# Start-up of the one-hot lookup path: which PSUM banks the id spreads and first lookups use, and when the later spreads run

A Trainium2 kernel in raw Bass, reviewed for correctness before it was run.

## The reference

~~~python
import numpy as np
import jax
import jax.numpy as jnp
def _softmax(x, axis=-1):
    return jax.nn.softmax(x, axis=axis)
def _gelu(x):
    return jax.nn.gelu(x, approximate=True)
def _silu(x):
    return jax.nn.silu(x)
def _sigmoid(x):
    return jax.nn.sigmoid(x)
def _layernorm(x, axis=-1, eps=1e-05):
    m = jnp.mean(x, axis=axis, keepdims=True)
    v = jnp.var(x, axis=axis, keepdims=True)
    return (x - m) / jnp.sqrt(v + eps)
def _scatter_add(tgt, idx, src, axis=0):
    return tgt.at[idx].add(src)
def _segment_sum(src, seg, n):
    return jax.ops.segment_sum(src, seg, n)
kernel_name = 'mk_dlrm_tower_d1_rec_r8_b8615d'
def setup_inputs(seed: int=0):
    np.random.seed(seed)
    _w = jnp.asarray
    def _rec_inputs():
        import jax
        import jax.numpy as jnp
        _tk = jax.random.key(seed)
        ids = jnp.stack([jax.random.randint(jax.random.fold_in(_tk, 200 + f), (2048,), 0, v, jnp.int32) for f, v in enumerate([1250, 12500, 1250, 12500, 125000, 1250, 1000, 1250, 12500, 1250, 12500, 12500, 1250, 12500, 1000, 12500, 12500, 1000, 1250, 1250, 1000, 1000, 1250, 1250, 1250, 1250])], axis=1)
        tbl_0 = 0.05 * jax.random.normal(jax.random.fold_in(_tk, 500 + 0), (1250, 128), jnp.float32)
        tbl_1 = 0.05 * jax.random.normal(jax.random.fold_in(_tk, 500 + 1), (12500, 128), jnp.float32)
        tbl_2 = 0.05 * jax.random.normal(jax.random.fold_in(_tk, 500 + 2), (1250, 128), jnp.float32)
        tbl_3 = 0.05 * jax.random.normal(jax.random.fold_in(_tk, 500 + 3), (12500, 128), jnp.float32)
        tbl_4 = 0.05 * jax.random.normal(jax.random.fold_in(_tk, 500 + 4), (125000, 128), jnp.float32)
        tbl_5 = 0.05 * jax.random.normal(jax.random.fold_in(_tk, 500 + 5), (1250, 128), jnp.float32)
        tbl_6 = 0.05 * jax.random.normal(jax.random.fold_in(_tk, 500 + 6), (1000, 128), jnp.float32)
        tbl_7 = 0.05 * jax.random.normal(jax.random.fold_in(_tk, 500 + 7), (1250, 128), jnp.float32)
        tbl_8 = 0.05 * jax.random.normal(jax.random.fold_in(_tk, 500 + 8), (12500, 128), jnp.float32)
        tbl_9 = 0.05 * jax.random.normal(jax.random.fold_in(_tk, 500 + 9), (1250, 128), jnp.float32)
        tbl_10 = 0.05 * jax.random.normal(jax.random.fold_in(_tk, 500 + 10), (12500, 128), jnp.float32)
        tbl_11 = 0.05 * jax.random.normal(jax.random.fold_in(_tk, 500 + 11), (12500, 128), jnp.float32)
        tbl_12 = 0.05 * jax.random.normal(jax.random.fold_in(_tk, 500 + 12), (1250, 128), jnp.float32)
        tbl_13 = 0.05 * jax.random.normal(jax.random.fold_in(_tk, 500 + 13), (12500, 128), jnp.float32)
        tbl_14 = 0.05 * jax.random.normal(jax.random.fold_in(_tk, 500 + 14), (1000, 128), jnp.float32)
        tbl_15 = 0.05 * jax.random.normal(jax.random.fold_in(_tk, 500 + 15), (12500, 128), jnp.float32)
        tbl_16 = 0.05 * jax.random.normal(jax.random.fold_in(_tk, 500 + 16), (12500, 128), jnp.float32)
        tbl_17 = 0.05 * jax.random.normal(jax.random.fold_in(_tk, 500 + 17), (1000, 128), jnp.float32)
        tbl_18 = 0.05 * jax.random.normal(jax.random.fold_in(_tk, 500 + 18), (1250, 128), jnp.float32)
        tbl_19 = 0.05 * jax.random.normal(jax.random.fold_in(_tk, 500 + 19), (1250, 128), jnp.float32)
        tbl_20 = 0.05 * jax.random.normal(jax.random.fold_in(_tk, 500 + 20), (1000, 128), jnp.float32)
        tbl_21 = 0.05 * jax.random.normal(jax.random.fold_in(_tk, 500 + 21), (1000, 128), jnp.float32)
        tbl_22 = 0.05 * jax.random.normal(jax.random.fold_in(_tk, 500 + 22), (1250, 128), jnp.float32)
        tbl_23 = 0.05 * jax.random.normal(jax.random.fold_in(_tk, 500 + 23), (1250, 128), jnp.float32)
        tbl_24 = 0.05 * jax.random.normal(jax.random.fold_in(_tk, 500 + 24), (1250, 128), jnp.float32)
        tbl_25 = 0.05 * jax.random.normal(jax.random.fold_in(_tk, 500 + 25), (1250, 128), jnp.float32)
        _rk = jax.random.fold_in(_tk, 7)
        r_bottom_output = -0.000520686 + 1.00062 * jax.random.normal(jax.random.fold_in(_rk, 101), (2048, 128), jnp.float32)
        W_top1 = 0.0456912 * jax.random.normal(jax.random.fold_in(_tk, 801), (479, 512), jnp.float32)
        W_top2 = 0.0441942 * jax.random.normal(jax.random.fold_in(_tk, 802), (512, 256), jnp.float32)
        W_top3 = 0.0625 * jax.random.normal(jax.random.fold_in(_tk, 803), (256, 1), jnp.float32)
        b_top1 = jnp.zeros((512,), jnp.float32)
        b_top2 = jnp.zeros((256,), jnp.float32)
        return (r_bottom_output, ids, tbl_0, tbl_1, tbl_2, tbl_3, tbl_4, tbl_5, tbl_6, tbl_7, tbl_8, tbl_9, tbl_10, tbl_11, tbl_12, tbl_13, tbl_14, tbl_15, tbl_16, tbl_17, tbl_18, tbl_19, tbl_20, tbl_21, tbl_22, tbl_23, tbl_24, tbl_25, W_top1, b_top1, W_top2, b_top2, W_top3)
    r_bottom_output, ids, tbl_0, tbl_1, tbl_2, tbl_3, tbl_4, tbl_5, tbl_6, tbl_7, tbl_8, tbl_9, tbl_10, tbl_11, tbl_12, tbl_13, tbl_14, tbl_15, tbl_16, tbl_17, tbl_18, tbl_19, tbl_20, tbl_21, tbl_22, tbl_23, tbl_24, tbl_25, W_top1, b_top1, W_top2, b_top2, W_top3 = _rec_inputs()
    def _L0_rec_setup():
        import jax, jax.numpy as jnp
        import numpy as np
        NUM_FEATURES = 27
        _TRIU_I, _TRIU_J = np.triu_indices(NUM_FEATURES, k=1)
        key = jax.random.key(seed)
        k1, k2 = jax.random.split(key)
        bottom_output = jax.random.normal(k1, (2048, 128), dtype=jnp.float32)
        embeddings = jax.random.normal(k2, (2048, 26, 128), dtype=jnp.float32)
        return {'bottom_output': bottom_output, 'embeddings': embeddings}
    _L0_rec_all = _L0_rec_setup()
    _L0_rec_in = {k: v for k, v in _L0_rec_all.items() if k in ()}
    del _L0_rec_all
    return {'r_bottom_output': r_bottom_output, 'ids': ids, 'tbl_0': tbl_0, 'tbl_1': tbl_1, 'tbl_2': tbl_2, 'tbl_3': tbl_3, 'tbl_4': tbl_4, 'tbl_5': tbl_5, 'tbl_6': tbl_6, 'tbl_7': tbl_7, 'tbl_8': tbl_8, 'tbl_9': tbl_9, 'tbl_10': tbl_10, 'tbl_11': tbl_11, 'tbl_12': tbl_12, 'tbl_13': tbl_13, 'tbl_14': tbl_14, 'tbl_15': tbl_15, 'tbl_16': tbl_16, 'tbl_17': tbl_17, 'tbl_18': tbl_18, 'tbl_19': tbl_19, 'tbl_20': tbl_20, 'tbl_21': tbl_21, 'tbl_22': tbl_22, 'tbl_23': tbl_23, 'tbl_24': tbl_24, 'tbl_25': tbl_25, 'W_top1': W_top1, 'b_top1': b_top1, 'W_top2': W_top2, 'b_top2': b_top2, 'W_top3': W_top3}
def reference(r_bottom_output, ids, tbl_0, tbl_1, tbl_2, tbl_3, tbl_4, tbl_5, tbl_6, tbl_7, tbl_8, tbl_9, tbl_10, tbl_11, tbl_12, tbl_13, tbl_14, tbl_15, tbl_16, tbl_17, tbl_18, tbl_19, tbl_20, tbl_21, tbl_22, tbl_23, tbl_24, tbl_25, W_top1, b_top1, W_top2, b_top2, W_top3):
    import jax
    import jax.numpy as jnp
    def _L0_rec_ref(bottom_output, embeddings):
        import jax, jax.numpy as jnp
        import numpy as np
        NUM_FEATURES = 27
        _TRIU_I, _TRIU_J = np.triu_indices(NUM_FEATURES, k=1)
        all_emb = jnp.concatenate([bottom_output[:, None, :], embeddings], axis=1)
        gram = jnp.einsum('bfd,bgd->bfg', all_emb, all_emb)
        return gram[:, _TRIU_I, _TRIU_J]
    e = jnp.stack([tbl_0[ids[:, 0]], tbl_1[ids[:, 1]], tbl_2[ids[:, 2]], tbl_3[ids[:, 3]], tbl_4[ids[:, 4]], tbl_5[ids[:, 5]], tbl_6[ids[:, 6]], tbl_7[ids[:, 7]], tbl_8[ids[:, 8]], tbl_9[ids[:, 9]], tbl_10[ids[:, 10]], tbl_11[ids[:, 11]], tbl_12[ids[:, 12]], tbl_13[ids[:, 13]], tbl_14[ids[:, 14]], tbl_15[ids[:, 15]], tbl_16[ids[:, 16]], tbl_17[ids[:, 17]], tbl_18[ids[:, 18]], tbl_19[ids[:, 19]], tbl_20[ids[:, 20]], tbl_21[ids[:, 21]], tbl_22[ids[:, 22]], tbl_23[ids[:, 23]], tbl_24[ids[:, 24]], tbl_25[ids[:, 25]]], axis=1)
    z = _L0_rec_ref(r_bottom_output, e)
    z = z.reshape(z.shape[0], -1)
    h = jnp.concatenate([z, r_bottom_output], axis=1)
    h = jnp.maximum(h @ W_top1 + b_top1, 0.0)
    h = jnp.maximum(h @ W_top2 + b_top2, 0.0)
    y = h @ W_top3
    return y
_drawn_inputs = setup_inputs
def setup_inputs(seed=0):
    import zlib
    import numpy as np
    out = dict(_drawn_inputs(seed))
    spreads = {'b_top1': (0.0, 0.1), 'b_top2': (0.0, 0.1)}
    factors = {}
    for name, (base, spread) in spreads.items():
        noise = np.random.default_rng([zlib.crc32(name.encode()), seed]).standard_normal(out[name].shape)
        drawn = base * np.exp(spread * noise) if base else spread * noise
        out[name] = jnp.asarray(drawn.astype(out[name].dtype))
    for name, factor in factors.items():
        out[name] = (out[name] * factor).astype(out[name].dtype)
    return out
~~~

## The kernel before

This version passed the check below.

~~~python
import concourse.bass as bass
from concourse import mybir
from contextlib import ExitStack
P = 128
BATCH = 2048
TILES = BATCH // P
D = 128
TABLES = 26
SLOTS = TABLES + 1
PAD = 32
GRP = P // 4
NG = SLOTS - 1
N1, N2 = 512, 256
C1 = N1 // P
PAIRS = SLOTS * (SLOTS - 1) // 2
HALF = SLOTS // 2
CHUNKS = [min(P, PAIRS - P * c) for c in range(-(-PAIRS // P))]
ROUND = 4
GROUPS_PER_STEP = 8
GRAM_STEPS = GRP // GROUPS_PER_STEP
ROWS = 3 * PAD + SLOTS
PAIR = 2 * P
PARTS = 3
def pair_row(f, g):
    return f * SLOTS - f * (f + 1) // 2 + g - f - 1
def w1_pieces():
    runs = [(NG * (HALF - r) - HALF + r, NG - r, pair_row(r, r + 1)) for r in range(HALF + 1)]
    runs += [(NG * (HALF - r) - HALF, r, pair_row(NG - r, NG - r + 1)) for r in range(1, HALF)]
    pieces = []
    for at, count, row in runs:
        while count:
            inside = min(count, P - at % P)
            pieces.append((at // P, at % P, inside, row))
            at, count, row = at + inside, count - inside, row + inside
    return pieces
def rounds_of(slots):
    runs = []
    for k in slots:
        if runs and runs[-1][-1] == k - 1 and len(runs[-1]) < ROUND:
            runs[-1].append(k)
        else:
            runs.append([k])
    rounds = []
    for run in runs:
        if rounds and sum(map(len, rounds[-1])) + len(run) <= ROUND:
            rounds[-1].append(run)
        else:
            rounds.append([run])
    return rounds
def build(nc, bottom, ids, tables, w1, b1, w2, b2, w3, out):
    fp32, bf16, fp16, i16 = mybir.dt.float32, mybir.dt.bfloat16, mybir.dt.float16, mybir.dt.int16
    ALU = mybir.AluOpType
    ACT = mybir.ActivationFunctionType
    hot_rows = min(tbl.shape[0] for tbl in tables)
    hot = [f for f in range(TABLES) if tables[f].shape[0] == hot_rows]
    HOT = len(hot)
    HC = -(-hot_rows // P)
    HP = hot_rows // HC
    assert HC * HP == hot_rows and hot_rows <= 2048
    hot_slots = rounds_of([1 + f for f in hot])
    rounds = rounds_of([k for k in range(SLOTS) if k - 1 not in hot])
    ROUNDS = len(rounds)
    COLUMNS = SLOTS - HOT
    per_bank = ((ROUNDS + 1) // 2, ROUNDS // 2)
    first_column = [sum(len(run) for rnd in rounds[:r] for run in rnd) for r in range(ROUNDS)]
    hot_buffer = [u % 2 if u < HOT - 1 or HOT % 2 == 0 else 2 for u in range(HOT)]
    hot_buffers = max(hot_buffer) + 1
    first_buffer = [u % hot_buffers for u in range(HOT)]
    bottom_v = bottom.rearrange("(p t) d -> p t d", t=TILES)
    ids_v = ids.rearrange("(p t) f -> p t f", t=TILES)
    with ExitStack() as ctx:
        def sb(name, shape, dt=fp32):
            return ctx.enter_context(nc.sbuf_tensor(name, shape, dt))
        def ps(name, shape, dt=fp32):
            return ctx.enter_context(nc.psum_tensor(name, shape, dt))
        def sem(name):
            return ctx.enter_context(nc.semaphore(name))
        ident = sb("ident", [P, P])
        ident_bf = sb("ident_bf", [P, P], bf16)
        ident_fp16 = sb("ident_fp16", [P, P], fp16)
        ids_all = sb("ids_all", [P, TILES, TABLES], mybir.dt.int32)
        ids_hot = sb("ids_hot", [P, HOT, TILES], fp16)
        ids_wide = sb("ids_wide", [P, HOT, BATCH], fp16)
        row_number = sb("row_number", [P, HC], fp16)
        row_wide = sb("row_wide", [P, HC, PAIR], fp16)
        tab_parts = sb("tab_parts", [HP, HOT, PARTS, HC * D], bf16)
        onehot = [sb(f"onehot{k}", [HP, HC, PAIR], bf16) for k in range(hot_buffers)]
        hotT = sb("hotT", [P, HOT, BATCH])
        tab = [hotT[0:HP, u, BATCH - HC * D:BATCH] for u in range(HOT)]
        idx = [sb(f"idx{s}", [P, TABLES], mybir.dt.int32) for s in range(2)]
        X = [sb(f"X{s}", [P, COLUMNS, D]) for s in range(2)]
        XT = [sb(f"XT{s}", [P, P, PAD]) for s in range(2)]
        gram_sb = sb("gram_sb", [P, NG, GRP])
        Z = sb("Z", [P, NG, PAD])
        folded = sb("folded", [P, HALF + 1, NG])
        fill_mask = sb("fill_mask", [P, HALF - 1, HALF - 1])
        ZT = sb("ZT", [P, len(CHUNKS), P])
        bottomT = [sb(f"bottomT{s}", [P, P]) for s in range(2)]
        XT16 = [x[:].rearrange("d p f -> d (p f)").bitcast(i16).rearrange("d (p c) -> d p c", p=P) for x in XT]
        w1_sb = sb("w1_sb", [P, len(CHUNKS) + 1, N1])
        w2_sb = sb("w2_sb", [P, C1, N2])
        b1_sb = sb("b1_sb", [P, C1])
        b2_sb = sb("b2_sb", [P, N2])
        w3_sb = sb("w3_sb", [P, N2])
        h1T = sb("h1T", [P, C1, P])
        h2 = sb("h2", [P, N2])
        prod = sb("prod", [P, N2])
        ysum = sb("ysum", [P, 1])
        y = sb("y", [P, TILES])
        xt_ps = [ps(f"xt_ps{k}", [P, 2 * ROUND, P], bf16) for k in range(2)]
        gram_ps = ps("gram_ps", [P, 2, 512])
        hot_ps = ps("hot_ps", [P, PAIR])
        zt_ps = ps("zt_ps", [P, len(CHUNKS), P])
        h2_ps = zt_ps[:, 0:2, :].rearrange("p c n -> p (c n)")
        h1_ps = [ps(f"h1_ps{k}", [P, 512]) for k in range(2)]
        ids_in = [sem(f"ids_in{s}") for s in range(2)]
        bottom_in = [sem(f"bottom_in{s}") for s in range(2)]
        gathered = [[sem(f"gathered{s}_{r}") for r in range(ROUNDS)] for s in range(2)]
        mask_ones = sem("mask_ones")
        mask_ready = sem("mask_ready")
        folded_high = sem("folded_high")
        folded_all = sem("folded_all")
        bottomt_moved = sem("bottomt_moved")
        ident_zero = sem("ident_zero")
        ident_ready = sem("ident_ready")
        pads_zero = sem("pads_zero")
        w1_in = sem("w1_in")
        w2_in = sem("w2_in")
        vecs_in = sem("vecs_in")
        xt_full = [sem(f"xt_full{k}") for k in range(2)]
        xt_moved = [sem(f"xt_moved{k}") for k in range(2)]
        gram_full = sem("gram_full")
        gram_dve = sem("gram_dve")
        gram_act = sem("gram_act")
        z_ready = sem("z_ready")
        zt_full = sem("zt_full")
        zt_moved = sem("zt_moved")
        h1_full = sem("h1_full")
        h1_moved = sem("h1_moved")
        h2_full = sem("h2_full")
        h2_moved = sem("h2_moved")
        prod_done = sem("prod_done")
        y_ready = sem("y_ready")
        y_out = sem("y_out")
        all_ids_in = sem("all_ids_in")
        ids_hot_ready = sem("ids_hot_ready")
        idents_cast = sem("idents_cast")
        rows_counted = sem("rows_counted")
        rows_wide = sem("rows_wide")
        tab_in = [sem(f"tab_in{u}") for u in range(HOT)]
        tab_cast = [sem(f"tab_cast{k}") for k in range(2)]
        tab_rest = sem("tab_rest")
        tab_last = sem("tab_last")
        wide_full = sem("wide_full")
        wide_moved = sem("wide_moved")
        onehot_ready = sem("onehot_ready")
        hot_full = sem("hot_full")
        hot_moved = sem("hot_moved")
        hot_steps = sem("hot_steps")
        hot_placed = sem("hot_placed")
        load_steps = sem("load_steps")
        gather_steps = sem("gather_steps")
        fold_steps = sem("fold_steps")
        block = ctx.enter_context(nc.Block())
        def slots_of(r):
            return [k for run in rounds[r] for k in run]
        def tables_of(r):
            return [k - 1 for k in slots_of(r) if k > 0]
        moves = [sum(len(rounds[r]) for r in range(k, ROUNDS, 2)) for k in range(2)]
        hot_moves, u0 = [], 0
        for rnd in hot_slots:
            for run in rnd:
                hot_moves.append((u0, run))
                u0 += len(run)
        def moves_before(r):
            return sum(len(rounds[q]) for q in range(r % 2, r, 2))
        def wait(eng, s, value):
            if not (isinstance(value, int) and value <= 0):
                eng.wait_ge(s, value)
        def pipeline(eng, step):
            last = TILES // 2 - 1
            step(0, 0, 0, False, True)
            step(1, 0, 1, True, True)
            with eng.Fori(1, last) as n:
                step(2 * n, n, 0, True, True)
                step(2 * n + 1, n, 1, True, True)
            step(2 * last, last, 0, True, False)
            step(2 * last + 1, last, 1, True, False)
        SPREADS = HOT * TILES // 4
        spread_banks = [gram_ps[:, 0, :], gram_ps[:, 1, :], h1_ps[0][:], h1_ps[1][:]]
        def spreads(u):
            return HOT + u * (SPREADS - HOT) // HOT
        def buffer_of(m, u):
            return onehot[(first_buffer if isinstance(m, int) and m == 0 else hot_buffer)[u]]
        def late_lookup(t, s):
            return s == 0 and not (isinstance(t, int) and t == 0)
        @block.sync
        def _(sp):
            def load_tile(t, s):
                wait(sp, xt_full[1], per_bank[1] * (t - 1))
                sp.sem_inc(load_steps, 1)
                sp.dma_start(idx[s][:], ids_v[:, t, :]).then_inc(ids_in[s], 16)
                sp.dma_start(X[s][:, 0, :], bottom_v[:, t, :]).then_inc(bottom_in[s], 16)
            load_tile(0, 0)
            sp.dma_start(ids_all[:], ids_v).then_inc(all_ids_in, 16)
            for u, f in enumerate(hot):
                sp.dma_start(tab[u], tables[f].rearrange("(p c) d -> p (c d)", p=HP)).then_inc(tab_in[u], 16)
            load_tile(1, 1)
            for c, row, count, w_row in w1_pieces():
                sp.dma_start(w1_sb[row:row + count, c, :], w1[w_row:w_row + count, :]).then_inc(w1_in, 16)
            sp.dma_start(w1_sb[:, len(CHUNKS), :], w1[PAIRS:PAIRS + D, :]).then_inc(w1_in, 16)
            sp.dma_start(w2_sb[:], w2.rearrange("(c p) n -> p c n", c=C1)).then_inc(w2_in, 16)
            for c in range(C1):
                sp.dma_start(b1_sb[:, c:c + 1], b1[P * c:P * (c + 1)].rearrange("(p o) -> p o", o=1)
                             ).then_inc(vecs_in, 16)
            sp.dma_start(b2_sb[:], b2.rearrange("(o n) -> o n", o=1).to_broadcast([P, N2])).then_inc(vecs_in, 16)
            sp.dma_start(w3_sb[:], w3.rearrange("n o -> o n").to_broadcast([P, N2])).then_inc(vecs_in, 16)
            with sp.Fori(1, TILES // 2) as n:
                load_tile(2 * n, 0)
                load_tile(2 * n + 1, 1)
            sp.wait_ge(y_ready, TILES)
            sp.dma_start(out.rearrange("(p t) o -> p (t o)", t=TILES), y[:]).then_inc(y_out, 16)
            sp.wait_ge(y_out, 16)
        w1_loads = 1 + len(w1_pieces())
        @block.gpsimd
        def _(pool):
            def gather(t, n, s):
                pool.wait_ge(ids_in[s], 16 * (n + 1))
                wait(pool, xt_full[1], per_bank[1] * (t - 1))
                pool.sem_inc(gather_steps, 1)
                for r in range(ROUNDS):
                    for f in tables_of(r):
                        column = first_column[r] + slots_of(r).index(1 + f)
                        pool.indirect_dma_start(X[s][:, column, :], None, tables[f],
                                                bass.IndirectOffsetOnAxis(idx[s][:, f:f + 1], 0)
                                                ).then_inc(gathered[s][r], 16)
            pool.memset(ident[:], 0.0).then_inc(ident_zero, 1)
            pool.wait_ge(ident_zero, 1)
            pool.affine_select(out=ident[:], in_=ident[:], compare_op=ALU.not_equal, fill=1.0, base=0,
                               pattern=[[-1, P]], channel_multiplier=1).then_inc(ident_ready, 1)
            pool.memset(fill_mask[:], 1.0).then_inc(mask_ones, 1)
            pool.wait_ge(mask_ones, 1)
            pool.affine_select(out=fill_mask[:], in_=fill_mask[:], compare_op=ALU.is_ge, fill=0.0,
                               base=HALF - 2, pattern=[[-1, HALF - 1], [-1, HALF - 1]], channel_multiplier=0).then_inc(mask_ready, 1)
            pool.iota(row_number[:], pattern=[[1, HC]], base=0, channel_multiplier=HC,
                      allow_small_or_imprecise_dtypes=True).then_inc(rows_counted, 1)
            gather(0, 0, 0)
            gather(1, 0, 1)
            with pool.Fori(1, TILES // 2) as n:
                gather(2 * n, n, 0)
                gather(2 * n + 1, n, 1)
        @block.tensor
        def _(pe):
            def spread_ids(k_from, k_to):
                for k in range(k_from, k_to):
                    u, four = k % HOT, k // HOT
                    wait(pe, wide_moved, k - 3)
                    for j in range(4):
                        t = 4 * four + j
                        mm = pe.matmul(spread_banks[k % 4][:, P * j:P * (j + 1)],
                                       ids_hot[:, u, t:t + 1].to_broadcast([P, P]), ident_fp16[:],
                                       start=True, stop=True)
                    mm.then_inc(wide_full, 1)
            def lookup(m, u, part_from, part_to):
                if part_from == 0:
                    pe.wait_ge(onehot_ready, HOT * m + u + 1)
                    wait(pe, hot_moved, HOT * m + u)
                for k in range(part_from, part_to):
                    part, c = k // HC, k % HC
                    mm = pe.matmul(hot_ps[:], tab_parts[:, u, part, D * c:D * (c + 1)],
                                   buffer_of(m, u)[:, c, :], start=(k == 0), stop=(k == PARTS * HC - 1))
                if part_to == PARTS * HC:
                    mm.then_inc(hot_full, 1)
            def lookup_segment(m, j):
                half = PARTS * HC // 2
                lookup(m, j // 2, half * (j % 2), half * (j % 2 + 1))
            def transposes(t, n, s, r):
                k = r % 2
                if r == 0:
                    pe.wait_ge(bottom_in[s], 16 * (n + 1))
                pe.wait_ge(gathered[s][r], 16 * len(tables_of(r)) * (n + 1))
                wait(pe, xt_moved[k], moves[k] * t + moves_before(r))
                for j in range(len(slots_of(r))):
                    halves = X[s][:, first_column[r] + j, :].bitcast(bf16).rearrange("p (d h) -> p h d", h=2)
                    for h in range(2):
                        mm = pe.transpose(xt_ps[k][:, 2 * j + h, :], halves[:, h, :], ident_bf[:])
                mm.then_inc(xt_full[k], 1)
            def gram(t, s, r):
                if r == 0:
                    pe.wait_ge(xt_moved[0], moves[0] * (t + 1))
                    pe.wait_ge(xt_moved[1], moves[1] * (t + 1))
                    pe.wait_ge(hot_placed, len(hot_moves) * (t + 1))
                for b in range(2):
                    half = 2 * GRAM_STEPS * t + 2 * r + b
                    wait(pe, gram_dve, half - 1)
                    wait(pe, gram_act, half - 1)
                    for k in range(GROUPS_PER_STEP // 2):
                        grp = GROUPS_PER_STEP * r + GROUPS_PER_STEP // 2 * b + k
                        four = XT[s][:, 4 * grp:4 * (grp + 1), :]
                        mm = pe.matmul(gram_ps[0:ROWS, b, k * 4 * NG:(k + 1) * 4 * NG],
                                       four.rearrange("d q f -> d (q f)")[:, 0:ROWS], four[:, :, 1:SLOTS],
                                       start=True, stop=True)
                    mm.then_inc(gram_full, 1)
            def z_transposes(t):
                pe.wait_ge(folded_all, t + 1)
                wait(pe, h2_moved, t)
                pairs = folded[:].rearrange("p r c -> p (r c)")[:, HALF:HALF + PAIRS]
                for c, k in enumerate(CHUNKS):
                    mm = pe.transpose(zt_ps[0:k, c, :], pairs[:, P * c:P * c + k], ident[:])
                mm.then_inc(zt_full, 1)
            def layer1(t, s, c_from, c_to):
                if c_from == 0:
                    pe.wait_ge(w1_in, 16 * w1_loads)
                    pe.wait_ge(bottomt_moved, t + 1)
                    pe.wait_ge(zt_moved, t + 1)
                    wait(pe, h1_moved, C1 * t)
                for c in range(c_from, c_to):
                    outputs = slice(P * c, P * (c + 1))
                    h1_out = h1_ps[c // 2][:, P * (c % 2):P * (c % 2 + 1)]
                    for j, k in enumerate(CHUNKS):
                        pe.matmul(h1_out, w1_sb[0:k, j, outputs], ZT[0:k, j, :], start=(j == 0), stop=False)
                    pe.matmul(h1_out, w1_sb[:, len(CHUNKS), outputs], bottomT[s][:], start=False,
                              stop=True).then_inc(h1_full, 1)
            def layer2(t):
                pe.wait_ge(w2_in, 16)
                for c in range(C1):
                    pe.wait_ge(h1_moved, C1 * t + c + 1)
                    mm = pe.matmul(h2_ps[:, 0:N2], h1T[:, c, :], w2_sb[:, c, :], start=(c == 0), stop=(c == C1 - 1))
                mm.then_inc(h2_full, 1)
            def step(t, n, s, mlp, lookups):
                segments = iter(range(4) if s == 0 else range(4, 2 * HOT - 1))
                last = s == 1 and not lookups
                def segment():
                    if lookups:
                        lookup_segment(n + 1, next(segments))
                first = isinstance(t, int) and t == 0
                if not first:
                    transposes(t, n, s, 0)
                    transposes(t, n, s, 1)
                if late_lookup(t, s):
                    lookup_segment(n, 2 * HOT - 1)
                if s == 1:
                    segment()
                if mlp:
                    z_transposes(t - 1)
                if not first:
                    transposes(t, n, s, 2)
                    transposes(t, n, s, 3)
                if mlp:
                    layer1(t - 1, 1 - s, 0, C1 // 2)
                if not first:
                    transposes(t, n, s, 4)
                    transposes(t, n, s, 5)
                if mlp:
                    layer1(t - 1, 1 - s, C1 // 2, C1)
                segment()
                gram(t, s, 0)
                if mlp and not last:
                    layer2(t - 1)
                gram(t, s, 1)
                segment()
                gram(t, s, 2)
                segment()
                gram(t, s, 3)
                segment()
                if last:
                    layer2(t - 1)
            assert ROUNDS == 6 and GRAM_STEPS == 4 and HOT == 5
            pe.wait_ge(idents_cast, 2)
            pe.wait_ge(ids_hot_ready, HOT)
            pe.wait_ge(pads_zero, 3)
            spread_ids(0, HOT)
            for u in range(HOT):
                pe.wait_ge(tab_cast[0], u + 1)
                pe.wait_ge(tab_cast[1], u + 1)
                pe.wait_ge(tab_last, u + 1)
                lookup(0, u, 0, PARTS * HC)
                if u < HOT - 1:
                    transposes(0, 0, 0, u)
                spread_ids(spreads(u), spreads(u + 1))
            transposes(0, 0, 0, 4)
            transposes(0, 0, 0, 5)
            pe.wait_ge(ident_ready, 1)
            pe.wait_ge(wide_moved, SPREADS)
            pipeline(pe, step)
            z_transposes(TILES - 1)
            layer1(TILES - 1, 1, 0, C1)
            layer2(TILES - 1)
        def move_xt(eng, copy, t, n, s, r):
            k = r % 2
            eng.wait_ge(xt_full[k], per_bank[k] * t + r // 2 + 1)
            wait(eng, gram_full, 2 * GRAM_STEPS * (t - 1))
            j = 0
            for run in rounds[r]:
                m = len(run)
                dst = XT16[s][:, :, 2 * run[0]:2 * (run[0] + m)].rearrange("d (grp q) c -> d c q grp", q=4)
                src = xt_ps[k][:, 2 * j:2 * (j + m), :].bitcast(i16).rearrange("d c (q grp) -> d c q grp", q=4)
                copy(dst, src).then_inc(xt_moved[k], 1)
                j += m
        def move_gram(eng, copy, t, r, quadrants, done, fine):
            for first, banks in ((0, 1), (1, 1)) if fine else ((0, 2),):
                eng.wait_ge(gram_full, 2 * GRAM_STEPS * t + 2 * r + first + banks)
                wait(eng, z_ready, t)
                for q in quadrants:
                    rows = slice(PAD * q, PAD * (q + 1))
                    src = gram_ps[rows, first:first + banks, 0:16 * NG].rearrange("p b (m n) -> p b m n", n=4 * NG)
                    group = GROUPS_PER_STEP * r + GROUPS_PER_STEP // 2 * first
                    dst = gram_sb[rows, :, group:group + GROUPS_PER_STEP // 2 * banks]
                    last = copy(dst.rearrange("p g (b m) -> p b m g", b=banks), src[:, :, :, NG * q:NG * (q + 1)])
                last.then_inc(done, banks)
        @block.vector
        def _(dve):
            copy = nc.vector.tensor_copy
            def z_blocks(t):
                dve.wait_ge(gram_dve, 2 * GRAM_STEPS * (t + 1))
                dve.wait_ge(gram_act, 2 * GRAM_STEPS * (t + 1))
                wait(dve, folded_all, t)
                dve.transpose(Z[:].rearrange("p g f -> p (g f)"),
                              gram_sb[:].rearrange("p g r -> p (g r)")).then_inc(z_ready, 1)
                dve.wait_ge(z_ready, t + 1)
                wait(dve, zt_full, t)
                dve.tensor_copy(folded[:], Z[:, :, HALF::-1].rearrange("p g f -> p f g")).then_inc(folded_high, 1)
                dve.wait_ge(folded_high, t + 1)
                dve.sem_inc(fold_steps, 1)
                first = PAD * (HALF - 1) + HALF + 1 + PAD + 1
                low = Z[:].rearrange("p g f -> p (g f)")[:, first:first + (PAD + 1) * (HALF - 1)]
                dve.copy_predicated(folded[:, 1:HALF, 0:HALF - 1], fill_mask[:].bitcast(mybir.dt.int32),
                                    low.rearrange("p (r c) -> p r c", c=PAD + 1)[:, :, 0:HALF - 1]
                                    ).then_inc(folded_all, 1)
            def one_hot(m, u):
                wait(dve, wide_moved, u + 1 if isinstance(m, int) and m == 0 else SPREADS)
                if isinstance(m, int) and m == 0:
                    wait(dve, hot_full, u + 1 - hot_buffers)
                elif u == 0 and isinstance(m, int) and m == 1:
                    dve.wait_ge(hot_full, HOT)
                else:
                    before = [v for v in range(u) if hot_buffer[v] == hot_buffer[u]]
                    if before:
                        dve.wait_ge(hot_full, HOT * m + before[-1] + 1)
                    else:
                        last = max(v for v in range(HOT) if hot_buffer[v] == hot_buffer[u])
                        wait(dve, hot_full, HOT * (m - 1) + last + 1)
                ids_of = ids_wide[0:HP, u:u + 1, bass.ds(PAIR * m, PAIR)]
                dve.tensor_tensor(buffer_of(m, u)[:], ids_of.to_broadcast([HP, HC, PAIR]),
                                  row_wide[0:HP], ALU.is_equal).then_inc(onehot_ready, 1)
            def move_zt(t):
                dve.wait_ge(zt_full, t + 1)
                wait(dve, h1_full, C1 * t)
                dve.tensor_copy(ZT[:], zt_ps[:]).then_inc(zt_moved, 1)
            def layer3(t):
                dve.wait_ge(h2_full, t + 1)
                wait(dve, prod_done, t)
                dve.tensor_tensor(h2[:], h2_ps[:, 0:N2], b2_sb[:], ALU.add).then_inc(h2_moved, 1)
                dve.wait_ge(h2_moved, t + 1)
                wait(dve, y_ready, t)
                dve.scalar_tensor_tensor(prod[:], h2[:], 0.0, w3_sb[:], ALU.max, ALU.mult,
                                         accum_out=ysum[:]).then_inc(prod_done, 1)
                dve.wait_ge(prod_done, t + 1)
                dve.tensor_copy(y[:, bass.ds(t, 1)], ysum[:]).then_inc(y_ready, 1)
            def step(t, n, s, mlp, lookups):
                if lookups and s == 0:
                    one_hot(n + 1, 0)
                if mlp:
                    move_zt(t - 1)
                if not (isinstance(t, int) and t == 0):
                    move_xt(dve, copy, t, n, s, 2)
                    move_xt(dve, copy, t, n, s, 4)
                if lookups:
                    one_hot(n + 1, (1, 3)[s])
                move_gram(dve, copy, t, 0, (0, 1), gram_dve, not lookups)
                last = s == 1 and not lookups
                if mlp and not last:
                    layer3(t - 1)
                move_gram(dve, copy, t, 1, (0, 1), gram_dve, not lookups)
                if lookups and s == 1:
                    one_hot(n + 1, 4)
                move_gram(dve, copy, t, 2, (0, 1), gram_dve, not lookups)
                if lookups and s == 0:
                    one_hot(n + 1, 2)
                move_gram(dve, copy, t, 3, (0, 1), gram_dve, not lookups)
                z_blocks(t)
                if last:
                    layer3(t - 1)
            for s in range(2):
                dve.memset(XT[s][:, :, SLOTS:PAD], 0.0).then_inc(pads_zero, 1)
            dve.memset(zt_ps[:], 0.0).then_inc(pads_zero, 1)
            dve.wait_ge(ident_ready, 1)
            dve.tensor_copy(ident_fp16[:], ident[:]).then_inc(idents_cast, 1)
            dve.tensor_copy(ident_bf[:], ident[:]).then_inc(idents_cast, 1)
            dve.wait_ge(rows_counted, 1)
            dve.tensor_copy(row_wide[:], row_number[:].rearrange("p (c o) -> p c o", o=1
                                                                 ).to_broadcast([P, HC, PAIR])).then_inc(rows_wide, 1)
            dve.wait_ge(all_ids_in, 16)
            for u, f in enumerate(hot):
                dve.tensor_copy(ids_hot[:, u, :], ids_all[:, :, f]).then_inc(ids_hot_ready, 1)
            dve.wait_ge(rows_wide, 1)
            def after_part0(u):
                dve.wait_ge(tab_cast[0], u + 1)
                dve.tensor_tensor(tab[u], tab[u], tab_parts[:, u, 0, :], ALU.subtract).then_inc(tab_rest, 1)
            after_part0(0)
            for u in range(HOT):
                if u + 1 < HOT:
                    after_part0(u + 1)
                dve.wait_ge(tab_cast[1], u + 1)
                dve.tensor_tensor(tab_parts[:, u, 2, :], tab[u], tab_parts[:, u, 1, :],
                                  ALU.subtract).then_inc(tab_last, 1)
                if u < 3:
                    one_hot(0, u)
            one_hot(0, 3)
            move_xt(dve, copy, 0, 0, 0, 2)
            one_hot(0, 4)
            move_xt(dve, copy, 0, 0, 0, 4)
            dve.wait_ge(mask_ready, 1)
            dve.wait_ge(vecs_in, 16 * (C1 + 2))
            pipeline(dve, step)
            move_zt(TILES - 1)
            layer3(TILES - 1)
        @block.scalar
        def _(act):
            copy = nc.scalar.copy
            def move_bottom(t, s):
                act.wait_ge(xt_moved[0], moves[0] * t + 1)
                wait(act, h1_full, C1 * (t - 1))
                act.copy(bottomT[s][:].rearrange("d (q grp) -> d q grp", q=4),
                         XT[s][:, :, 0].rearrange("d (grp q) -> d q grp", q=4)).then_inc(bottomt_moved, 1)
            def relu_h1(t, c_from, c_to):
                for c in range(c_from, c_to):
                    act.wait_ge(h1_full, C1 * t + c // 2 * 2 + 2)
                    wait(act, h2_full, t)
                    act.activation(h1T[:, c, :], h1_ps[c // 2][:, P * (c % 2):P * (c % 2 + 1)], ACT.Relu,
                                   bias=b1_sb[:, c:c + 1]).then_inc(h1_moved, 1)
            def keep_hot(m, u):
                act.wait_ge(hot_full, HOT * m + u + 1)
                act.sem_inc(hot_steps, 1)
                act.copy(hotT[:, u, bass.ds(PAIR * m, PAIR)], hot_ps[:]).then_inc(hot_moved, 1)
            def place_hot(t, n, s):
                act.wait_ge(hot_moved, HOT * (n + 1))
                wait(act, gram_full, 2 * GRAM_STEPS * (t - 1))
                act.sem_inc(hot_steps, 1)
                for u0, run in hot_moves:
                    dst = XT[s][:, :, run[0]:run[0] + len(run)].rearrange("d (grp q) c -> d c q grp", q=4)
                    src = hotT[:, u0:u0 + len(run), bass.ds(P * t, P)].rearrange("d c (q grp) -> d c q grp", q=4)
                    act.copy(dst, src).then_inc(hot_placed, 1)
            def step(t, n, s, mlp, lookups):
                first = isinstance(t, int) and t == 0
                if not first:
                    move_xt(act, copy, t, n, s, 0)
                    move_xt(act, copy, t, n, s, 1)
                if late_lookup(t, s):
                    keep_hot(n, HOT - 1)
                if not first:
                    move_xt(act, copy, t, n, s, 3)
                place_hot(t, n, s)
                if mlp:
                    relu_h1(t - 1, 0, C1 // 2)
                if not first:
                    move_xt(act, copy, t, n, s, 5)
                move_bottom(t, s)
                if mlp:
                    relu_h1(t - 1, C1 // 2, C1)
                if lookups and s == 1:
                    keep_hot(n + 1, 2)
                move_gram(act, copy, t, 0, (2, 3), gram_act, not lookups)
                move_gram(act, copy, t, 1, (2, 3), gram_act, not lookups)
                if lookups and s == 0:
                    keep_hot(n + 1, 0)
                move_gram(act, copy, t, 2, (2, 3), gram_act, not lookups)
                if lookups and s == 1:
                    keep_hot(n + 1, 3)
                move_gram(act, copy, t, 3, (2, 3), gram_act, not lookups)
                if lookups and s == 0:
                    keep_hot(n + 1, 1)
            def part0(u):
                act.wait_ge(tab_in[u], 16)
                act.copy(tab_parts[:, u, 0, :], tab[u]).then_inc(tab_cast[0], 1)
            def keep_spread(k):
                act.wait_ge(wide_full, k + 1)
                u, four = k % HOT, k // HOT
                act.copy(ids_wide[:, u, 4 * P * four:4 * P * (four + 1)], spread_banks[k % 4]
                         ).then_inc(wide_moved, 1)
            part0(0)
            part0(1)
            keep_spread(0)
            for u in range(HOT):
                act.wait_ge(tab_rest, u + 1)
                act.copy(tab_parts[:, u, 1, :], tab[u]).then_inc(tab_cast[1], 1)
                if u + 2 < HOT:
                    part0(u + 2)
                if u + 1 < HOT:
                    keep_spread(u + 1)
            for u in range(HOT):
                keep_hot(0, u)
                if u in (0, 1, 3):
                    move_xt(act, copy, 0, 0, 0, u)
                for k in range(spreads(u), spreads(u + 1)):
                    keep_spread(k)
            move_xt(act, copy, 0, 0, 0, 5)
            act.wait_ge(vecs_in, 16 * (C1 + 2))
            pipeline(act, step)
            relu_h1(TILES - 1, 0, C1)
_INS = (["r_bottom_output", "ids"] + [f"tbl_{f}" for f in range(TABLES)]
        + ["W_top1", "b_top1", "W_top2", "b_top2", "W_top3"])
def kernel(**inputs):
    import numpy as _np
    import concourse.bacc as _bacc
    from concourse import mybir as _mybir
    from concourse.bass_utils import run_bass_kernel_spmd as _run
    nc = _bacc.Bacc("TRN2", target_bir_lowering=False, num_devices=1)
    arrays, dram = {}, {}
    for name in _INS:
        a = _np.ascontiguousarray(inputs[name])
        arrays[f"in_{name}_dram"] = a
        dram[name] = nc.dram_tensor(f"in_{name}_dram", a.shape, _mybir.dt.from_np(a.dtype),
                                    kind="ExternalInput").ap()
    out = nc.dram_tensor("out_0_dram", (BATCH, 1), _mybir.dt.float32, kind="ExternalOutput").ap()
    build(nc, dram["r_bottom_output"], dram["ids"], [dram[f"tbl_{f}"] for f in range(TABLES)],
          dram["W_top1"], dram["b_top1"], dram["W_top2"], dram["b_top2"], dram["W_top3"], out)
    r = _run(nc, [arrays], core_ids=[0])
    return r.results[0]["out_0_dram"]
~~~

## The change

The change shortens the time before the first tile enters the pipeline. Only the five id spreads that batch columns 0 to 511 need are done up front, through the two layer-1 banks, and the other fifteen move behind the first pipeline step. The first five table lookups rotate over three banks (`hot_ps` and the two halves of `gram_ps`), so TensorE need not wait for ScalarE after each one. The first tile's transposes are regrouped around those lookups.

~~~diff
--- before.py
+++ after.py
@@ -176,21 +176,23 @@
             return sum(len(rounds[q]) for q in range(r % 2, r, 2))
         def wait(eng, s, value):
             if not (isinstance(value, int) and value <= 0):
                 eng.wait_ge(s, value)
-        def pipeline(eng, step):
+        def pipeline(eng, step, after_first=lambda: None):
             last = TILES // 2 - 1
             step(0, 0, 0, False, True)
+            after_first()
             step(1, 0, 1, True, True)
             with eng.Fori(1, last) as n:
                 step(2 * n, n, 0, True, True)
                 step(2 * n + 1, n, 1, True, True)
             step(2 * last, last, 0, True, False)
             step(2 * last + 1, last, 1, True, False)
         SPREADS = HOT * TILES // 4
-        spread_banks = [gram_ps[:, 0, :], gram_ps[:, 1, :], h1_ps[0][:], h1_ps[1][:]]
-        def spreads(u):
-            return HOT + u * (SPREADS - HOT) // HOT
+        spread_banks = [h1_ps[k][:] for k in range(2)]
+        hot_banks = [bank[:, 0:PAIR] for bank in (hot_ps, gram_ps[:, 0, :], gram_ps[:, 1, :])]
+        def bank_of(m, u):
+            return hot_banks[u % len(hot_banks) if isinstance(m, int) and m == 0 else 0]
         def buffer_of(m, u):
             return onehot[(first_buffer if isinstance(m, int) and m == 0 else hot_buffer)[u]]
         def late_lookup(t, s):
             return s == 0 and not (isinstance(t, int) and t == 0)
@@ -253,22 +255,22 @@
         def _(pe):
             def spread_ids(k_from, k_to):
                 for k in range(k_from, k_to):
                     u, four = k % HOT, k // HOT
-                    wait(pe, wide_moved, k - 3)
+                    wait(pe, wide_moved, k - 1)
                     for j in range(4):
                         t = 4 * four + j
-                        mm = pe.matmul(spread_banks[k % 4][:, P * j:P * (j + 1)],
+                        mm = pe.matmul(spread_banks[k % 2][:, P * j:P * (j + 1)],
                                        ids_hot[:, u, t:t + 1].to_broadcast([P, P]), ident_fp16[:],
                                        start=True, stop=True)
                     mm.then_inc(wide_full, 1)
             def lookup(m, u, part_from, part_to):
                 if part_from == 0:
                     pe.wait_ge(onehot_ready, HOT * m + u + 1)
-                    wait(pe, hot_moved, HOT * m + u)
+                    wait(pe, hot_moved, u + 1 - len(hot_banks) if isinstance(m, int) and m == 0 else HOT * m + u)
                 for k in range(part_from, part_to):
                     part, c = k // HC, k % HC
-                    mm = pe.matmul(hot_ps[:], tab_parts[:, u, part, D * c:D * (c + 1)],
+                    mm = pe.matmul(bank_of(m, u), tab_parts[:, u, part, D * c:D * (c + 1)],
                                    buffer_of(m, u)[:, c, :], start=(k == 0), stop=(k == PARTS * HC - 1))
                 if part_to == PARTS * HC:
                     mm.then_inc(hot_full, 1)
             def lookup_segment(m, j):
@@ -370,20 +372,22 @@
             pe.wait_ge(ids_hot_ready, HOT)
             pe.wait_ge(pads_zero, 3)
             spread_ids(0, HOT)
             for u in range(HOT):
+                if u == 0:
+                    transposes(0, 0, 0, 0)
+                    transposes(0, 0, 0, 1)
                 pe.wait_ge(tab_cast[0], u + 1)
                 pe.wait_ge(tab_cast[1], u + 1)
                 pe.wait_ge(tab_last, u + 1)
                 lookup(0, u, 0, PARTS * HC)
-                if u < HOT - 1:
-                    transposes(0, 0, 0, u)
-                spread_ids(spreads(u), spreads(u + 1))
+                if u == HOT - 2:
+                    transposes(0, 0, 0, 2)
+                    transposes(0, 0, 0, 3)
             transposes(0, 0, 0, 4)
             transposes(0, 0, 0, 5)
-            pe.wait_ge(ident_ready, 1)
-            pe.wait_ge(wide_moved, SPREADS)
-            pipeline(pe, step)
+            pe.wait_ge(hot_moved, HOT)
+            pipeline(pe, step, lambda: spread_ids(HOT, SPREADS))
             z_transposes(TILES - 1)
             layer1(TILES - 1, 1, 0, C1)
             layer2(TILES - 1)
         def move_xt(eng, copy, t, n, s, r):
@@ -427,9 +431,9 @@
                 dve.copy_predicated(folded[:, 1:HALF, 0:HALF - 1], fill_mask[:].bitcast(mybir.dt.int32),
                                     low.rearrange("p (r c) -> p r c", c=PAD + 1)[:, :, 0:HALF - 1]
                                     ).then_inc(folded_all, 1)
             def one_hot(m, u):
-                wait(dve, wide_moved, u + 1 if isinstance(m, int) and m == 0 else SPREADS)
+                dve.wait_ge(wide_moved, SPREADS if not isinstance(m, int) else HOT if m == 1 else u + 1)
                 if isinstance(m, int) and m == 0:
                     wait(dve, hot_full, u + 1 - hot_buffers)
                 elif u == 0 and isinstance(m, int) and m == 1:
                     dve.wait_ge(hot_full, HOT)
@@ -503,13 +507,13 @@
                     after_part0(u + 1)
                 dve.wait_ge(tab_cast[1], u + 1)
                 dve.tensor_tensor(tab_parts[:, u, 2, :], tab[u], tab_parts[:, u, 1, :],
                                   ALU.subtract).then_inc(tab_last, 1)
-                if u < 3:
+                if u < hot_buffers:
                     one_hot(0, u)
-            one_hot(0, 3)
+            for u in range(hot_buffers, HOT):
+                one_hot(0, u)
             move_xt(dve, copy, 0, 0, 0, 2)
-            one_hot(0, 4)
             move_xt(dve, copy, 0, 0, 0, 4)
             dve.wait_ge(mask_ready, 1)
             dve.wait_ge(vecs_in, 16 * (C1 + 2))
             pipeline(dve, step)
@@ -531,9 +535,9 @@
                                    bias=b1_sb[:, c:c + 1]).then_inc(h1_moved, 1)
             def keep_hot(m, u):
                 act.wait_ge(hot_full, HOT * m + u + 1)
                 act.sem_inc(hot_steps, 1)
-                act.copy(hotT[:, u, bass.ds(PAIR * m, PAIR)], hot_ps[:]).then_inc(hot_moved, 1)
+                act.copy(hotT[:, u, bass.ds(PAIR * m, PAIR)], bank_of(m, u)).then_inc(hot_moved, 1)
             def place_hot(t, n, s):
                 act.wait_ge(hot_moved, HOT * (n + 1))
                 wait(act, gram_full, 2 * GRAM_STEPS * (t - 1))
                 act.sem_inc(hot_steps, 1)
@@ -575,9 +579,9 @@
                 act.copy(tab_parts[:, u, 0, :], tab[u]).then_inc(tab_cast[0], 1)
             def keep_spread(k):
                 act.wait_ge(wide_full, k + 1)
                 u, four = k % HOT, k // HOT
-                act.copy(ids_wide[:, u, 4 * P * four:4 * P * (four + 1)], spread_banks[k % 4]
+                act.copy(ids_wide[:, u, 4 * P * four:4 * P * (four + 1)], spread_banks[k % 2]
                          ).then_inc(wide_moved, 1)
             part0(0)
             part0(1)
             keep_spread(0)
@@ -589,15 +593,18 @@
                 if u + 1 < HOT:
                     keep_spread(u + 1)
             for u in range(HOT):
                 keep_hot(0, u)
-                if u in (0, 1, 3):
+                if u < 2:
                     move_xt(act, copy, 0, 0, 0, u)
-                for k in range(spreads(u), spreads(u + 1)):
-                    keep_spread(k)
+                if u == HOT - 2:
+                    move_xt(act, copy, 0, 0, 0, 3)
             move_xt(act, copy, 0, 0, 0, 5)
             act.wait_ge(vecs_in, 16 * (C1 + 2))
-            pipeline(act, step)
+            def keep_spreads():
+                for k in range(HOT, SPREADS):
+                    keep_spread(k)
+            pipeline(act, step, keep_spreads)
             relu_h1(TILES - 1, 0, C1)
 _INS = (["r_bottom_output", "ids"] + [f"tbl_{f}" for f in range(TABLES)]
         + ["W_top1", "b_top1", "W_top2", "b_top2", "W_top3"])
 def kernel(**inputs):
~~~

## The check

The check is the build for the chip, then a run in the instruction-level simulator with its race detector on. The run must end, and the outputs must be finite and agree with the reference within bounds. The ways it can end:

A. it passes
B. a data race: two accesses to the same memory (SBUF, PSUM or DRAM) that nothing orders, a PSUM bank conflict among them
C. a semaphore race: a wait that different increments can meet, or an increment or clear that is not ordered with a wait and can change what the wait sees
D. deadlock or hang: instructions wait on each other for ever, whether the build finds the cycle, the simulator stops, or the run times out
E. NaN or inf turns up in an output or on the way
F. wrong values: finite, but they differ from the reference by more than the check allows
G. a read of memory that was never written or still holds another tile's data, or an access out of bounds
H. the build refuses the kernel: no space, an operand or instruction that the hardware rules do not allow, or a check of the builder such as low-precision accumulation
I. the chip stops the program with an error

## The review, before the run

Constants used: HOT=5, HC=8, SPREADS=20, `hot_buffers`=3, ROUNDS=6, moves=[4,3], ROWS=3·32+27=123, NG=26.

**Spread banks.** Spread k writes `spread_banks[k % 2]` after `wait(pe, wide_moved, k - 1)`. This means `keep_spread(k-2)` has emptied that bank. Safe for k=0..19, including the resumption at k=5, which waits for 4.

**Columns of `ids_wide`.** Spreads 0..4 fill columns 0..511, which covers m=0 and m=1. `one_hot` waits for u+1, then HOT, then SPREADS once m is a loop value. Safe.

**`h1_ps` handed from spreads to layer 1.** The wait for `wide_moved` ≥ 20 before the pipeline is gone, and `wait(pe, h1_moved, C1 * t)` is empty at t=0.
- Before `layer1(0)`, PE runs `transposes(1, 0, 1, 2)`, which needs `xt_moved[0]` ≥ 5.
- Tile 0 gives 4. The fifth can come only from ScalarE's round-0 move of tile 1, because DVE's round-2 move waits for these very transposes.
- That ScalarE move follows `keep_spreads`, so the reads of spreads 18 and 19 are ordered before layer 1.

**Lookup banks.** `lookup(0, 3)` reuses `hot_ps` after `hot_moved` ≥ 1, and `lookup(0, 4)` reuses gram bank 0 after ≥ 2. `pe.wait_ge(hot_moved, HOT)` frees both gram banks before `gram(0, 0, 0)`. For m ≥ 1, `bank_of` returns `hot_ps`. Safe.

**One-hot buffers.** `one_hot(0, 3)` and `one_hot(0, 4)` wait for `hot_full` ≥ 1 and ≥ 2. m=1 starts after 5. Safe.

**Deadlock.**
- ScalarE's preamble needs `tab_rest` in steps that DVE reaches with at most `wide_moved` ≥ 3, already produced by then.
- - PE's transposes 2 and 3 need ScalarE moves 0 and 1, which of the lookups need only `hot_full` ≥ 1 and ≥ 2.
- `keep_hot(0, 3)` precedes move 3 on ScalarE, and `lookup(0, 3)` precedes transposes 3 on PE.
- After step 0 the spreads and `keep_spread` alternate with no third party.
- No cycle was found.

**Dropped `ident_ready` wait.** It is still implied through `idents_cast`.

**Initial contents of `gram_ps`: the place that deserves the least trust.** The Gram matmul writes `gram_ps[0:ROWS, b, ...]`, which is partitions 0..122. `move_gram` reads `rows = slice(PAD * q, PAD * (q + 1))`. For q=3 that is partitions 96..127, so partitions 123..127 are read without the Gram matmul ever writing them.
- Before the change, spreads 0 and 1 filled both banks on all 128 partitions and all 512 columns. That gave these pad rows finite values.
- Now only `lookup(0, 1)`, `lookup(0, 2)` and `lookup(0, 4)` touch those banks beforehand, and only columns 0..255 (`bank[:, 0:PAIR]`).
- For q=3 the read covers columns 104m+78..104m+103: 78..103, 182..207, 286..311 and 390..415. The last two ranges on partitions 123..127 have no writer anywhere.
- The only PSUM memset is `dve.memset(zt_ps[:], 0.0)`. None covers `gram_ps`.

The first ScalarE copy for quadrant 3 in `move_gram(act, copy, 0, 0, (2, 3), ...)` therefore reads never-written PSUM, which the simulator holds as NaN. No wait can repair this.

The values would not reach y. They land in `Z[:, g, 27:32]`, and `fill_mask` keeps only r+c ≤ 11, so f=15+r+c ≤ 26. An output comparison alone would not notice.

The existing zeroing of the XT pads and of `zt_ps` protects other values that never reach the output. This suggests that such reads are themselves checked. The report may be worded as an unwritten read or as NaN at that copy.

**Numerics.** The arithmetic of the lookups, Gram products and layers is unchanged.

Chances: A 8, B 3, C 1, D 2, E 36, F 1, G 47, H 1, I 1.
Forecast: G

## The result

The version read memory that it had not written, or went out of bounds.

~~~text
RuntimeError: Attempt to read data for psum tensor gram_ps (id: 3) accessed memory that's partially uninitialized
~~~

## The repair

A later version passed the same check. Against the failing version:

~~~diff
--- before.py
+++ after.py
@@ -188,8 +188,9 @@
             step(2 * last, last, 0, True, False)
             step(2 * last + 1, last, 1, True, False)
         SPREADS = HOT * TILES // 4
-        spread_banks = [h1_ps[k][:] for k in range(2)]
-        hot_banks = [bank[:, 0:PAIR] for bank in (hot_ps, gram_ps[:, 0, :], gram_ps[:, 1, :])]
+        hot_banks = [bank[:, 0:PAIR] for bank in [hot_ps] + h1_ps]
+        def spread_bank(k):
+            return gram_ps[:, k % 2, :] if k < HOT else h1_ps[k % 2][:]
         def bank_of(m, u):
             return hot_banks[u % len(hot_banks) if isinstance(m, int) and m == 0 else 0]
         def buffer_of(m, u):
@@ -259,7 +260,7 @@
                     wait(pe, wide_moved, k - 1)
                     for j in range(4):
                         t = 4 * four + j
-                        mm = pe.matmul(spread_banks[k % 2][:, P * j:P * (j + 1)],
+                        mm = pe.matmul(spread_bank(k)[:, P * j:P * (j + 1)],
                                        ids_hot[:, u, t:t + 1].to_broadcast([P, P]), ident_fp16[:],
                                        start=True, stop=True)
                     mm.then_inc(wide_full, 1)
@@ -580,7 +581,7 @@
             def keep_spread(k):
                 act.wait_ge(wide_full, k + 1)
                 u, four = k % HOT, k // HOT
-                act.copy(ids_wide[:, u, 4 * P * four:4 * P * (four + 1)], spread_banks[k % 2]
+                act.copy(ids_wide[:, u, 4 * P * four:4 * P * (four + 1)], spread_bank(k)
                          ).then_inc(wide_moved, 1)
             part0(0)
             part0(1)
~~~

## Why

**The fault.** `move_gram` reads five partitions of `gram_ps` that the Gram matmul never writes. The change took away the earlier write that had given them contents.

**What the Gram matmul writes.** Its output is `gram_ps[0:ROWS, b, k * 4 * NG:(k + 1) * 4 * NG]`. ROWS is 3·32+27 = 123 and NG is 26. It therefore fills partitions 0..122 and columns 0..415 of each bank.

**What is read.** `move_gram` takes `rows = slice(PAD * q, PAD * (q + 1))`, which for q=3 is partitions 96..127. Its columns are 104m+78..104m+103 for m = 0..3: 78..103, 182..207, 286..311 and 390..415. Partitions 123..127 lie inside the read and outside the Gram output.

**Before the change.** `spread_banks` began with `gram_ps[:, 0, :], gram_ps[:, 1, :]`. Each spread writes four blocks of 128 columns on all 128 partitions. Spreads 0 and 1 therefore filled both banks before any Gram product, and later spreads refilled them. Partitions 123..127 kept the finite ids of the last ones there, spreads 16 and 17.

**After the change.** The spreads went to `h1_ps`. The only other writers of `gram_ps` are the lookups of m=0: u=1 and u=4 in bank 0, and u=2 in bank 1. They use `bank[:, 0:PAIR]`, which is columns 0..255. On partitions 123..127, columns 286..311 and 390..415 of both banks have no writer in the whole kernel.

**The order of events.**
- In `step(0, 0, 0, False, True)`, `fine` is false, so each copy spans both banks.
- ScalarE waits for `gram_full` ≥ 2 and copies quadrant 2, which is fully written.
- It then copies quadrant 3. That read covers 32 partitions × 208 elements, and 5 × 104 = 520 of them were never written.

This fits "partially uninitialized" and the tensor name `gram_ps`. VectorE reads only quadrants 0 and 1, and `keep_hot` reads only what a lookup has just filled. Only the quadrant-3 copies read unwritten bytes of `gram_ps`.

**The repair.** `return gram_ps[:, k % 2, :] if k < HOT else h1_ps[k % 2][:]` removes the fault. Spreads 0..4 again write both Gram banks in full before `gram(0, 0, 0)`. The two `spread_bank(k)` lines apply that choice to the writer on TensorE and the reader on ScalarE.

The new `hot_banks` line initialises nothing in `gram_ps`. It moves lookups 1, 2 and 4 of m=0 to `h1_ps` (0 and 3 stay in `hot_ps`), so they do not share banks with those spreads. Without it, `lookup(0, 1)` would overwrite bank 0 while nothing it waits for shows spread 4 evacuated (not run). No printed line of the repair is unrelated, and its parts were not run separately.

**Cure or silence.** The quadrant-3 copy still takes 32 partitions, and the five pad rows now carry leftover ids. The bytes really are written, so the read is defined. It still depends on another phase having filled the bank. The values are discarded later, so no result needed correcting.

**What is not settled.** The message names no engine, partition or column. That it is the first quadrant-3 copy follows from the code.

## On a chip

By the code, the output would not change: the five rows land in `Z[:, g, 27:32]`, and `folded` takes only f = 0..13 and, under `fill_mask`, f ≤ 26. The Trainium skill's page "PSUM — Partial Sum Buffer" says PSUM reads 0.0 in a fresh process and otherwise keeps what the previous kernel left, so the copy would carry zeros or stale values that are then dropped. No chip run is shown, so on this evidence only the checker objects.

## The review in hindsight

The review named the cause and the letter. The deciding step was to compare the 123 partitions of the Gram output with the 32-partition slice read for q=3, and then to ask who else writes partitions 123..127: "The last two ranges on partitions 123..127 have no writer anywhere." It carried this to exact columns and saw that the lookups cover only 0..255, so a bank that looks used is still only half filled.

It also showed that the values are masked before y, which ruled out wrong output as the first sign. The forecast of a failure rather than a pass rested on an inference, that zeroing `zt_ps` and the XT pads "suggests that such reads are themselves checked". The run agreed with it. Between G and E the review gave no deciding reason: it said that the report might be worded either way.

There is no real flaw. The bank, order and deadlock claims it closed agree with the printed code.

## What to carry to other kernels

When a scratch use of a PSUM bank moves elsewhere, list what the old use left behind and which later reads relied on it. A full-bank write can be the only initialiser of pad rows. Compare partitions and columns of each read with the union of all writes ordered before it, not with the main producer alone, especially where a matmul writes 123 rows and a copy takes whole 32-row quadrants. Data that is masked later still has to be written before a copy reads it if the run is to pass this check.
